# A change to a kernel

A Trainium2 kernel in Tile for eight cores. Each change is traced through the code before it is run; then its result is given, and at the end why.

## The inputs

From the reference program:

~~~python
kernel_name = 'mk_adaln_d2_jaxref_r8_3ee3b4'
~~~

The reference program's inputs, by name, type and shape, before any split over the cores:

~~~text
L0_attn_x: bfloat16 [1, 2048, 256]
L0_attn_Wq: bfloat16 [256, 256]
L0_attn_bq: bfloat16 [256]
L0_attn_Wk: bfloat16 [256, 256]
L0_attn_bk: bfloat16 [256]
L0_attn_Wv: bfloat16 [256, 256]
L0_attn_bv: bfloat16 [256]
L0_ffn_router_w: bfloat16 [8, 256]
L0_ffn_gate_w: bfloat16 [8, 256, 176]
L0_ffn_up_w: bfloat16 [8, 256, 176]
L0_ffn_down_w: bfloat16 [8, 176, 256]
L0_ffn_s_gate_w: bfloat16 [256, 352]
L0_ffn_s_gate_b: bfloat16 [352]
L0_ffn_s_up_w: bfloat16 [256, 352]
L0_ffn_s_up_b: bfloat16 [352]
L0_ffn_s_down_w: bfloat16 [352, 256]
L0_ffn_s_down_b: bfloat16 [256]
L0_c: bfloat16 [1, 256]
L0_wmod: bfloat16 [256, 1536]
L1_attn_A_l: bfloat16 [32, 32]
L1_attn_r_l: bfloat16 [1]
L1_attn_B_l: bfloat16 [32, 32]
L1_attn_C_l: bfloat16 [32, 32]
L1_ffn_weight: bfloat16 [256, 256]
L1_ffn_bias: bfloat16 [256]
L1_c: bfloat16 [1, 256]
L1_wmod: bfloat16 [256, 1536]
~~~

## The kernel

This version passes the check below. Parts that the changes do not touch are left out, as marked.

~~~python
import numpy as np
import concourse.bass as bass
import concourse.tile as tile
from concourse import mybir
F32 = mybir.dt.float32
BF = mybir.dt.bfloat16
ALU = mybir.AluOpType
ACT = mybir.ActivationFunctionType
AX = mybir.AxisListType
ET = mybir.EngineType
LIMIT = float((4 * 64) ** 2)
P = 128
CORES = [list(range(8))]
def input_shard_spec():
    return {"L0_attn_x": (None, ("core_a", "core_b", "hbm"), None)}
class K:
    def __init__(self, tc, ins, outs):
        self.tc, self.nc, self.ins, self.out = tc, tc.nc, ins, outs[0]
    def early_loads(self):
        nc, ins, w = self.nc, self.ins, self.w
        warm = w.tile([P, 1], F32, name="warm")
        nc.vector.memset(warm[:], 0.0)
        self.xt = w.tile([P, 2, 256], BF, name="xt")
        nc.sync.dma_start(out=self.xt[:], in_=ins["L0_attn_x"][0].rearrange("(s p) f -> p s f", p=P))
        self.wmod = [w.tile([P, 2, 1536], BF, name=f"wmod{l}") for l in range(2)]
        self.wm = [ins[f"L{l}_wmod"].rearrange("(k p) f -> p k f", p=P) for l in range(2)]
        self.c = [w.tile([P, 2], BF, name=f"c{l}") for l in range(2)]
# ... lines 28 to 30 left out
        def wload(name, key):
            t = w.tile([P, 2, 256], BF, name=name)
            nc.sync.dma_start(out=t[:], in_=ins[key].rearrange("(k p) f -> p k f", p=P))
            return t
        def col(key):
            t = w.tile([P, 2], BF, name=key + "_c")
            nc.sync.dma_start(out=t[:], in_=ins[key].rearrange("(k p) -> p k", p=P))
            return t
# ... lines 39 to 42 left out
        self.mhalf = w.tile([P, 2], F32, name="mhalf")
        nc.gpsimd.memset(self.mhalf[:], -0.5)
        self.ones = w.tile([P, P], BF, name="ones")
        nc.gpsimd.memset(self.ones[:], 1.0)
        self.idb = w.tile([P, P], BF, name="idb")
        nc.gpsimd.affine_select(out=self.idb[:], in_=self.ones[:], pattern=[[1, P]], compare_op=ALU.is_equal, fill=0.0, base=0, channel_multiplier=-1)
        junk = self.op.tile([P, 512], F32, tag="O", name="junk")
        for _ in range(34):
            nc.tensor.matmul(out=junk[:, 0:128], lhsT=self.ones[:], rhs=self.ones[:], start=True, stop=True)
        d = w.tile([P, 2, 4], BF, name="m4d")
        nc.gpsimd.affine_select(out=d[:], in_=self.ones[:, 0:8].rearrange("p (a i) -> p a i", a=2), pattern=[[-64, 2], [-16, 4]], compare_op=ALU.is_ge, fill=0.0, base=0, channel_multiplier=1)
        e = w.tile([P, 2, 4], BF, name="m4e")
        nc.gpsimd.affine_select(out=e[:], in_=d[:], pattern=[[64, 2], [16, 4]], compare_op=ALU.is_ge, fill=0.0, base=15, channel_multiplier=-1)
        m4 = w.tile([P, 4], BF, name="m4s")
        nc.gpsimd.tensor_tensor(out=m4[:], in0=e[:, 0, :], in1=e[:, 1, :], op=ALU.add)
        self.m4 = w.tile([P, 4, P], BF, name="m4")
        nc.vector.tensor_copy(out=self.m4[:], in_=m4[:].unsqueeze(2).to_broadcast([P, 4, P]))
        self.vk = w.tile([P, 2, 273], BF, name="vk")
        nc.gpsimd.memset(self.vk[:], 1.0)
        self.vmine = self.vk[:, :, 0:272].rearrange("p t (h d) -> p t h d", h=16)
        hd = w.tile([P, 8], BF, name="hd0")
        nc.gpsimd.affine_select(out=hd[:], in_=self.ones[:, 0:8], pattern=[[-16, 8]], compare_op=ALU.is_ge, fill=0.0, base=0, channel_multiplier=1)
        self.heads = w.tile([P, 8], BF, name="heads")
        nc.gpsimd.affine_select(out=self.heads[:], in_=hd[:], pattern=[[16, 8]], compare_op=ALU.is_ge, fill=0.0, base=15, channel_multiplier=-1)
        self.bkb, self.bqb = bk, bq
    def mid_loads(self):
        nc, ins, w = self.nc, self.ins, self.w
        nc.sync.dma_start(out=self.wmod[0][:, :, 512:1536], in_=self.wm[0][:, :, 512:1536])
        self.bv_r = self.row("L0_attn_bv")
        nc.sync.dma_start(out=self.c[1][:], in_=ins["L1_c"][0].rearrange("(k p) -> p k", p=P))
        self.rw = w.tile([8, 256], BF, name="rw")
        nc.sync.dma_start(out=self.rw[:], in_=ins["L0_ffn_router_w"][:, :])
    def row(self, key, n=256):
        t = self.w.tile([P, n], BF, name=key + "_r")
        self.nc.sync.dma_start(out=t[:], in_=self.ins[key].rearrange("(o f) -> o f", o=1).to_broadcast([P, n]))
        return t
    def late_loads(self):
        nc, ins, w = self.nc, self.ins, self.w
# ... lines 81 to 83 left out
        self.abc = w.tile([32, 3, 32], BF, name="abc")
# ... lines 85 to 87 left out
        self.fw = w.tile([P, 2, 256], BF, name="fw")
# ... lines 89 to 95 left out
        self.sel = w.tile([8, 11, P], BF, name="sel")
# ... lines 97 to 100 left out
        self.flag = w.tile([P, 1], F32, name="flag")
        nc.sync.dma_start(out=self.flag[:], in_=fld[bass.ds(self.pid, 1), :].rearrange("o p -> p o"))
        nc.sync.dma_start(out=self.gw[:, :, 1408:1760], in_=ins["L0_ffn_s_gate_w"].rearrange("(k p) i -> p k i", p=P))
        nc.sync.dma_start(out=self.uw[:, :, 1408:1760], in_=ins["L0_ffn_s_up_w"].rearrange("(k p) i -> p k i", p=P))
        nc.sync.dma_start(out=self.sb[0:1, 0, 0:352], in_=ins["L0_ffn_s_gate_b"].rearrange("(o f) -> o f", o=1))
        nc.sync.dma_start(out=self.sb[0:1, 1, 0:352], in_=ins["L0_ffn_s_up_b"].rearrange("(o f) -> o f", o=1))
        gw = ins["L0_ffn_gate_w"].rearrange("e (k p) i -> p k e i", p=P)
        uw = ins["L0_ffn_up_w"].rearrange("e (k p) i -> p k e i", p=P)
        for k in range(2):
            nc.sync.dma_start(out=self.gw[:, k, 0:1408].rearrange("p (e i) -> p e i", e=8), in_=gw[:, k])
            nc.sync.dma_start(out=self.uw[:, k, 0:1408].rearrange("p (e i) -> p e i", e=8), in_=uw[:, k])
    def dw_load(self):
        nc, ins = self.nc, self.ins
        nc.sync.dma_start(out=self.dw[:, 0:11, :], in_=ins["L0_ffn_down_w"].rearrange("e i f -> (e i) f").rearrange("(c p) f -> p c f", p=P))
        sd = ins["L0_ffn_s_down_w"]
        nc.sync.dma_start(out=self.dw[:, 11:13, :], in_=sd[0:256, :].rearrange("(c p) f -> p c f", p=P))
        nc.sync.dma_start(out=self.dw[0:96, 13, :], in_=sd[256:352, :])
    def pads(self):
        nc, w = self.nc, self.w
        self.gw = w.tile([P, 2, 1792], BF, name="gw")
        self.uw = w.tile([P, 2, 1792], BF, name="uw")
        self.dw = w.tile([P, 14, 256], BF, name="dw")
        self.sb = w.tile([P, 2, 384], BF, name="sbias")
        nc.gpsimd.memset(self.sb[:], 0.0)
        nc.gpsimd.memset(self.gw[:, :, 1760:1792], 0.0)
        nc.gpsimd.memset(self.uw[:, :, 1760:1792], 0.0)
        nc.gpsimd.memset(self.dw[96:128, 13, :], 0.0)
        self.idf = w.tile([P, P], F32, name="idf")
        nc.gpsimd.tensor_copy(out=self.idf[:], in_=self.idb[:])
        self.cb = [w.tile([P, 14, P], BF, name=f"cb{T}") for T in range(2)]
        for T in range(2):
            nc.gpsimd.memset(self.cb[T][:, 11:14, :], 0.5)
    def mod_prep(self, l):
        nc, w = self.nc, self.w
        c = self.c[l]
        th = w.tile([P, 2], F32, name=f"mt{l}")
        nc.scalar.activation(out=th[:], in_=c[:], func=ACT.Tanh, scale=0.5)
        nc.gpsimd.tensor_scalar(out=th[:], in0=th[:], scalar1=1.0, scalar2=0.5, op0=ALU.add, op1=ALU.mult)
        s = w.tile([P, 2], F32, name=f"ms{l}")
        nc.gpsimd.tensor_tensor(out=s[:], in0=th[:], in1=c[:], op=ALU.mult)
        hl = w.tile([P, 2, 2], BF, name=f"mhl{l}")
        nc.gpsimd.tensor_copy(out=hl[:, :, 0], in_=s[:])
        nc.gpsimd.tensor_tensor(out=hl[:, :, 1], in0=s[:], in1=hl[:, :, 0], op=ALU.subtract)
        return hl
    def mod_cols(self, l, hl, blocks, name):
        nc, w = self.nc, self.w
        n = len(blocks)
        ps = self.misc([P, n, 2, 2], F32)
        for i, b in enumerate(blocks):
            for f in range(2):
# ... lines 151 to 153 left out
        o = w.tile([P, n, 2], F32, name=name)
# ... lines 155 to 157 left out
    def mod_bcast(self, l, hl):
        nc, w = self.nc, self.w
        hb = w.tile([P, 2, 2, P], BF, name=f"mhb{l}")
        nc.gpsimd.tensor_copy(out=hb[:], in_=hl[:].unsqueeze(3).to_broadcast([P, 2, 2, P]))
        return hb
    def mod_row(self, l, hb, b, nm, lo=True):
        nc, w = self.nc, self.w
        ps = self.misc([P, 256], F32)
        o = w.tile([P, 256], F32, name=nm)
        self.rows[nm] = o
# ... lines 168 to 177 left out
    def clamp_gate(self, t, name):
        nc, w = self.nc, self.w
        s = w.tile(list(t.shape), F32, name=name + "_s")
        nc.vector.tensor_scalar(out=s[:], in0=t, scalar1=0.0, scalar2=2.0, op0=ALU.is_ge, op1=ALU.mult)
        m = w.tile(list(t.shape), F32, name=name + "_m")
        nc.vector.scalar_tensor_tensor(out=m[:], in0=t, scalar=-1.0, in1=t, op0=ALU.mult, op1=ALU.max)
        nc.vector.tensor_scalar(out=m[:], in0=m[:], scalar1=0.25, scalar2=None, op0=ALU.max)
        o = w.tile(list(t.shape), F32, name=name)
        nc.vector.scalar_tensor_tensor(out=o[:], in0=s[:], scalar=-1.0, in1=m[:], op0=ALU.add, op1=ALU.mult)
        return o
    def stats(self, tiles, tag):
        nc, s = self.nc, self.s
        n = len(tiles)
        st = s.tile([P, n, 6], F32, tag=tag + "st", name=tag + "st")
        mv = s.tile([P, n, 2], F32, tag=tag + "mv", name=tag + "mv")
        for i in range(n):
            nc.vector.bn_stats(out=st[:, i, :], in_=tiles[i])
            nc.vector.bn_aggr(out=mv[:, i, :], in_=st[:, i, :])
        return mv, self.rstd(mv, n, tag)
    def rstd(self, mv, n, tag):
        nc, s = self.nc, self.s
        rs = s.tile([P, n], F32, tag=tag + "rs", name=tag + "rs")
        ve = s.tile([P, n], F32, tag=tag + "ve", name=tag + "ve")
        nc.vector.tensor_scalar(out=ve[:], in0=mv[:, :, 1], scalar1=1e-5, scalar2=None, op0=ALU.add)
        nc.gpsimd.tensor_tensor(out=rs[:], in0=ve[:], in1=self.mhalf[:, 0:n], op=ALU.pow)
        return rs
    def norm(self, out, in_, mv, rs, i):
        self.nc.vector.tensor_scalar(out=out, in0=in_, scalar1=mv[:, i, 0:1], scalar2=rs[:, i:i + 1], op0=ALU.subtract, op1=ALU.mult)
    def misc(self, shape, dt):
        return self.mp.tile(shape, dt, tag="m", name="misc")
    def big(self, shape, dt):
        return self.gp.tile(shape, dt, tag="g", name="big") if self.tail else self.sp.tile(shape, dt, tag="S", name="big")
    def prep(self):
        nc, s, w = self.nc, self.s, self.w
        self.xn = w.tile([P, 2, 256], BF, name="xn")
# ... lines 213 to 215 left out
        self.bk = w.tile([P, 2], F32, name="bkf")
        nc.gpsimd.tensor_copy(out=self.bk[:], in_=self.bkb[:])
        self.bq = w.tile([P, 2], F32, name="bqf")
        nc.gpsimd.tensor_copy(out=self.bq[:], in_=self.bqb[:])
        pt = [self.big([P, 256], BF) for _ in range(2)]
        for i in range(2):
            self.norm(self.xn[:, i, :], self.xt[:, i, :], mv, rs, i)
            for c in range(2):
                nc.tensor.transpose(out=pt[c][:, i * P:(i + 1) * P], in_=self.xn[:, i, c * P:(c + 1) * P], identity=self.idb[:])
        hT = w.tile([P, 2, 256], BF, name="hT")
        nc.vector.tensor_scalar(out=hT[:, 0, :], in0=pt[0][:], scalar1=m0c[:, 1, 0:1], scalar2=m0c[:, 0, 0:1], op0=ALU.mult, op1=ALU.add)
        nc.scalar.activation(out=hT[:, 1, :], in_=pt[1][:], func=ACT.Identity, scale=m0c[:, 1, 1:2], bias=m0c[:, 0, 1:2])
        self.kmine = w.tile([P, 2, 2, P], BF, name="kmine")
        qt = w.tile([P, 2, 256], BF, name="qt")
        self.Q = [[w.tile([P, 4, P], BF, name=f"Q{T}{c}") for c in range(2)] for T in range(2)]
        def proj(ps, wt, fo):
            for k in range(2):
                nc.tensor.matmul(out=ps, lhsT=wt[:, k, fo * P:(fo + 1) * P], rhs=hT[:, k, :], start=(k == 0), stop=(k == 1))
        def expand(eng, T, c):
            eng.tensor_tensor(out=self.Q[T][c][:], in0=qt[:, c, T * P:(T + 1) * P].unsqueeze(1).to_broadcast([P, 4, P]),
                              in1=self.m4[:], op=ALU.mult)
        pk = [self.misc([P, 256], F32) for _ in range(2)]
        pq = [self.op.tile([P, 512], F32, tag="O", name="pq") for _ in range(2)]
        for fo in range(2):
# ... lines 240 to 245 left out
        def values():
            for t in range(2):
                pv = self.misc([P, 256], F32)
                for k in range(2):
                    nc.tensor.matmul(out=pv[:], lhsT=hT[:, k, t * P:(t + 1) * P], rhs=self.wv[:, k, :], start=(k == 0), stop=(k == 1))
                nc.vector.tensor_copy(out=self.vmine[:, t, :, 0:16], in_=pv[:].rearrange("p (h d) -> p h d", d=16))
        def norms(t, out):
            sq = s.tile([P, 2, 256], BF, tag="sq", name="sq")
            nc.vector.tensor_tensor(out=sq[:] if t is qt else sq[:].rearrange("p c (j t) -> p j c t", j=2), in0=t[:], in1=t[:], op=ALU.mult)
            yield
            ps = self.misc([8, 2, 256], F32)
            for c in range(2):
                nc.tensor.matmul(out=ps[:, c, :], lhsT=self.heads[:], rhs=sq[:, c, :], start=True, stop=True)
            nc.vector.tensor_reduce(out=out, in_=ps[:], axis=AX.X, op=ALU.max)
        def rest():
# ... lines 261 to 271 left out
            self.qm = w.tile([8, 2], F32, name="qmax")
# ... lines 273 to 279 left out
    def exchange(self):
        nc, w, tc = self.nc, self.w, self.tc
        self.ek = w.tile([P, 8, 512], BF, name="ek")
        self.ev = w.tile([P, 8, 546], BF, name="ev")
        self.every = w.tile([32, 8, 256], BF, name="every")
        self.evo = [w.tile([P, 8, 256], BF, name=f"evo{T}") for T in range(2)]
        self.ccx = tc.collective(replica_groups=CORES, shared_outs=[self.ek[:], self.ev[:], self.every[:], self.evo[0][:], self.evo[1][:]], sems=5)
        cc = self.cc = self.ccx.__enter__()
        self.bcast(0, self.ek, self.kmine[:].rearrange("p j c t -> p (j c t)"))
        self.values()
    def own_slot(self):
        nc = self.nc
        nc.sync.dma_start(out=self.ek[:, bass.ds(self.pid, 1), :], in_=self.ek[:, 7:8, :])
        nc.sync.dma_start(out=self.ev[:, bass.ds(self.pid, 1), :], in_=self.ev[:, 7:8, :])
    def kv(self, slot, j):
        if slot < 0:
            return (lambda c: self.kmine[:, j, c, :]), (lambda h: self.vmine[:, j, h, :])
        kk = self.ek[:, slot, :].rearrange("p (j c t) -> p j c t", j=2, c=2)
        vv = self.ev[:, slot, :].rearrange("p (j d) -> p j d", j=2)[:, :, 0:272].rearrange("p j (h d) -> p j h d", h=16)
        return (lambda c: kk[:, j, c, :]), (lambda h: vv[:, j, h, :])
    def scores(self, st):
        nc, T, c = self.nc, st["T"], st["c"]
        kf, st["vf"] = self.kv(st["slot"], st["j"])
        S = st["S"] = self.sp.tile([P, 8, P], F32, tag="S", name="S")
        for n in (2, 4) if self.idle else (4,):
            for i in range(2):
                rows = slice(64 * i, 64 * i + 64)
                nc.tensor.matmul(out=S[:, 4 * i:4 * i + n, :], lhsT=kf(c)[rows], rhs=self.Q[T][c][rows, 0:n, :], start=True, stop=True, skip_group_check=True)
    def exp(self, st):
        pe = st["pe"] = self.s.tile([P, 8, P], BF, tag="pexp", name="pexp", bufs=4)
        self.nc.scalar.activation(out=pe[:], in_=st["S"][:], func=ACT.Exp, scale=0.25)
    def av(self, st):
        nc, T, c = self.nc, st["T"], st["c"]
        if st["first"]:
            self.O[T] = self.op.tile([P, 512], F32, tag="O", name="O")
        O = self.O[T][:, 0:272].rearrange("p (h d) -> p h d", h=16)
        for i in range(8):
            nc.tensor.matmul(out=O[:, 8 * c + i, :], lhsT=st["pe"][:, i, :], rhs=st["vf"](8 * c + i),
                             start=(st["first"] and i == 0), stop=st["last"], skip_group_check=True)
        if st["last"]:
            if T == 1:
# ... lines 321 to 325 left out
    def pump(self):
        self.cols = 0
        for g in list(self.bg):
            if g[1] > 1:
                g[1] -= 1
                continue
            try:
                g[1] = next(g[0]) or 1
            except StopIteration:
                self.bg.remove(g)
        self.idle = self.cols < 200
    def attention(self, steps):
# ... lines 338 to 340 left out
        for i in range(n):
# ... lines 342 to 358 left out
            if nxt:
                self.exp(nxt)
        self.spin(2, False)
        self.av(steps[-1])
    def bound(self):
        nc, s, w = self.nc, self.s, self.w
        km = s.tile([8, 2], F32, tag="km", name="km")
# ... lines 366 to 368 left out
        kx = s.tile([8, 1], F32, tag="kx", name="kx")
        nc.vector.tensor_reduce(out=kx[:], in_=km[:], axis=AX.X, op=ALU.max)
        yield 2
        px = self.misc([1, 8], F32)
        nc.tensor.transpose(out=px[:], in_=kx[:], identity=self.idf[0:8, 0:8])
        mx = s.tile([1, 1], F32, tag="kmx", name="kmx")
        nc.vector.tensor_reduce(out=mx[:], in_=px[:], axis=AX.X, op=ALU.max)
        flag = w.tile([1, 1], mybir.dt.int32, name="unsafe")
# ... lines 377 to 379 left out
    def guard(self, pending):
        nc, s, w, tc = self.nc, self.s, self.w, self.tc
        rv, self.unsafe = self.unsafe, None
        with tc.If(rv > 0):
            nc.vector.tensor_copy(out=self.ek[:, 7, :], in_=self.kmine[:].rearrange("p j c t -> p (j c t)"))
            nc.vector.tensor_copy(out=self.ev[:, 7, :], in_=self.vk[:].rearrange("p j d -> p (j d)"))
            mx = w.tile([P, 2, 2, 2, 4, P], BF, name="gmx")
            acc = s.tile([P, 2, 272], F32, tag="hid", name="gacc")
# ... lines 388 to 392 left out
            def fetch(n):
                kc = s.tile([P, 2, P], BF, tag="uc2", name="gkc")
                nc.gpsimd.tensor_copy(out=kc[:], in_=ek[:, bass.ds(n, 1), :].rearrange("p o (c t) -> p (o c) t", c=2))
                return kc
            def scores(kc, T, c, g):
                S = self.misc([P, 4, P], F32)
                rows = slice(64 * g, 64 * g + 64)
                nc.tensor.matmul(out=S[:], lhsT=kc[rows, c, :], rhs=self.Q[T][c][rows, :, :], start=True, stop=True)
                return S
            with tc.For_i(0, 16) as n:
                kc = fetch(n)
                for T, c, g in combos:
                    S = scores(kc, T, c, g)
                    nc.vector.tensor_tensor(out=mx[:, T, c, g], in0=S[:], in1=mx[:, T, c, g], op=ALU.max)
            for T, c, g in combos:
                row = s.tile([1, 4, P], BF, tag="sg4", name="grow")
                nc.gpsimd.tensor_reduce(out=row[:], in_=mx[:, T, c, g], axis=AX.C, op=ALU.max)
                pb = self.misc([P, 4, P], F32)
                nc.tensor.matmul(out=pb[:], lhsT=self.ones[0:1, :], rhs=row[:], start=True, stop=True)
                nc.vector.tensor_copy(out=mx[:, T, c, g], in_=pb[:])
            with tc.For_i(0, 16) as n:
                kc = fetch(n)
                vc = s.tile([P, 16, 17], BF, tag="gvc", name="gvc", bufs=1)
                nc.gpsimd.tensor_copy(out=vc[:].rearrange("p h d -> p (h d)"), in_=ev[:, bass.ds(n, 1), 0:272].rearrange("p o d -> p (o d)"))
                for T, c, g in combos:
                    S = scores(kc, T, c, g)
                    pf = s.tile([P, 4, P], F32, tag="th4", name="gpf")
                    nc.vector.tensor_tensor(out=pf[:], in0=S[:], in1=mx[:, T, c, g], op=ALU.subtract)
                    pe = s.tile([P, 4, P], BF, tag="sg4", name="gpe")
                    nc.scalar.activation(out=pe[:], in_=pf[:], func=ACT.Exp, scale=0.25)
                    po = self.misc([P, 4, 17], F32)
                    h = 8 * c + 4 * g
                    for i in range(4):
                        nc.tensor.matmul(out=po[:, i, :], lhsT=pe[:, i, :], rhs=vc[:, h + i, :], start=True, stop=True)
                    a = acc[:, T, 17 * h:17 * h + 68]
                    nc.vector.tensor_tensor(out=a, in0=a, in1=po[:].rearrange("p h d -> p (h d)"), op=ALU.add)
            for T in range(2):
                O = acc[:, T, :].rearrange("p (h d) -> p h d", h=16)
                rec = s.tile([P, 16], F32, tag="rec16", name="grec")
                nc.vector.reciprocal(out=rec[:], in_=O[:, :, 16])
                t = s.tile([P, 16, 16], F32, tag="att16", name="gatt")
# ... lines 434 to 446 left out
    def a(self):
        next(self.first, None)
    def finish_half(self, T, c):
        nc, s, w = self.nc, self.s, self.w
        O = self.O[T][:, 0:272].rearrange("p (h d) -> p h d", h=16)
        if c != 1:
            self.x1[T] = w.tile([P, 256], F32, name=f"x1_{T}")
            self.st1[T] = w.tile([P, 1 if c is None else 2, 6], F32, name=f"st1_{T}")
# ... lines 455 to 457 left out
        rec = s.tile([P, n], F32, tag=f"rec{n}", name="rec")
        nc.vector.reciprocal(out=rec[:], in_=O[:, hs, 16])
        t = s.tile([P, n, 16], F32, tag=f"att{n}", name="att")
# ... lines 461 to 465 left out
    def ffn(self, T, tail):
# ... lines 467 to 469 left out
        mv = s.tile([P, 1, 2], F32, tag="fmv", name="fmv")
        nc.vector.bn_aggr(out=mv[:, 0, :], in_=self.st1[T][:])
        rs = self.rstd(mv, 1, "f")
        if tail:
            self.a()
        xn = s.tile([P, 256], F32, tag="fxn", name="fxn")
        self.norm(xn[:], x1[:], mv, rs, 0)
        x1s = w.tile([P, 256], F32, name=f"x1s_{T}")
        if tail:
            self.spin(11, False)
        else:
            nc.gpsimd.tensor_tensor(out=x1s[:], in0=x1[:], in1=self.R3[:], op=ALU.add)
            yield 4
        pt = [self.misc([P, P], F32) for _ in range(2)]
        hf = s.tile([P, 2, P], F32, tag="hf", name="hf")
        hb = s.tile([P, 2, P], BF, tag="hb", name="hb")
        self.cols += 256
        for c in range(2):
            nc.tensor.transpose(out=pt[c][:], in_=xn[:, c * P:(c + 1) * P], identity=self.idf[:])
        for c in range(2):
            sc, bi = self.m0c2[:, 1, c:c + 1], self.m0c2[:, 0, c:c + 1]
            if tail and c == 1:
                nc.scalar.activation(out=hf[:, c, :], in_=pt[c][:], func=ACT.Identity, scale=sc, bias=bi)
            else:
                nc.vector.tensor_scalar(out=hf[:, c, :], in0=pt[c][:], scalar1=sc, scalar2=bi, op0=ALU.mult, op1=ALU.add)
            if tail:
                nc.vector.tensor_copy(out=hb[:, c, :], in_=hf[:, c, :])
        if tail:
            self.spin(3)
            self.a()
            nc.gpsimd.tensor_tensor(out=x1s[:], in0=x1[:], in1=self.R3[:], op=ALU.add)
        else:
            nc.vector.tensor_copy(out=hb[:], in_=hf[:])
            yield 2
        hid = s.tile([P, 14, P], BF, tag="hid", name="hid")
        cn = s.tile([P, 8], F32, tag="cn", name="cn")
        cb = self.cb[T]
        def logits():
            pl = self.misc([P, 8], F32)
            self.cols += 256
            for c in range(2):
                nc.tensor.matmul(out=pl[:], lhsT=hf[:, c, :], rhs=self.rT[:, c, :], start=(c == 0), stop=(c == 1))
            return pl
        def route(pl):
            lg = s.tile([P, 8], F32, tag="lg", name="lg")
            nc.vector.tensor_copy(out=lg[:], in_=pl[:])
            mx = s.tile([P, 8], F32, tag="mx", name="mx")
            nc.vector.max(out=mx[:], in_=lg[:])
            dl = s.tile([P, 8], F32, tag="dl", name="dl")
            nc.vector.tensor_scalar(out=dl[:], in0=lg[:], scalar1=mx[:, 0:1], scalar2=None, op0=ALU.subtract)
            return lg, mx, dl
        def route2(lg, mx, dl):
            el = s.tile([P, 8], F32, tag="el", name="el")
            nc.scalar.activation(out=el[:], in_=dl[:], func=ACT.Exp)
            ce = s.tile([P, 8], F32, tag="ce", name="ce")
            den = s.tile([P, 1], F32, tag="den", name="den")
            nc.vector.scalar_tensor_tensor(out=ce[:], in0=lg[:], scalar=mx[:, 1:2], in1=el[:], op0=ALU.is_ge, op1=ALU.mult, accum_out=den[:])
            rd = s.tile([P, 1], F32, tag="rd", name="rd")
            nc.vector.reciprocal(out=rd[:], in_=den[:])
            nc.vector.tensor_scalar(out=cn[:], in0=ce[:], scalar1=rd[:], scalar2=None, op0=ALU.mult)
        def route_t():
            pc = self.misc([8, P], F32)[:] if tail else self.op.tile([8, 512], F32, tag="O", name="pc")[:, 0:P]
            nc.tensor.transpose(out=pc, in_=cn[:], identity=self.idf[:])
            cT = s.tile([8, P], BF, tag="cT", name="cT")
            nc.vector.tensor_copy(out=cT[:], in_=pc)
            return cT
        def select(a, n, cT):
            pb = self.misc([P, n, P], F32) if tail else self.op.tile([P, 4, P], F32, tag="O", name="pb")[:, 0:n, :]
            for j in range(n):
                nc.tensor.matmul(out=pb[:, j, :], lhsT=self.sel[:, a + j, :], rhs=cT[:], start=True, stop=True)
            if tail:
                return pb
            nc.vector.tensor_copy(out=cb[:, a:a + n, :], in_=pb)
        def scale(a, n, pb):
            nc.scalar.copy(out=cb[:, a:a + n, :], in_=pb[:])
            nc.vector.tensor_tensor(out=hid[:, a:a + n, :], in0=hid[:, a:a + n, :], in1=cb[:, a:a + n, :], op=ALU.mult)
        def gate_up(ch, pg, pu, halves=(0, 1)):
            sh = ch >= 11
            self.cols += 256 * len(halves)
            for u in halves:
                wt, ps = ((self.gw, pg), (self.uw, pu))[u]
                for k in range(2):
                    nc.tensor.matmul(out=ps, lhsT=wt[:, k, ch * P:(ch + 1) * P], rhs=hb[:, k, :], start=(k == 0), stop=(k == 1 and not sh))
                if sh:
                    nc.tensor.matmul(out=ps, lhsT=self.sb[:, u, (ch - 11) * P:(ch - 10) * P], rhs=self.ones[:], start=False, stop=True)
        def act(a, n, pg, pu, between=None):
            m = 4 if tail else 2
            th = s.tile([P, n, P], F32, tag=f"th{m}", name="th")
            nc.scalar.activation(out=th[:], in_=pg, func=ACT.Tanh, scale=0.5)
            uc = s.tile([P, n, P], BF, tag=f"uc{m}", name="uc")
            if tail:
                nc.scalar.copy(out=uc[:], in_=pu)
            sg = s.tile([P, n, P], BF, tag=f"sg{m}", name="sg")
            nc.vector.scalar_tensor_tensor(out=sg[:], in0=th[:], scalar=1.0, in1=pg, op0=ALU.add, op1=ALU.mult)
            if between:
                between()
            if tail and a == 11:
                nc.vector.scalar_tensor_tensor(out=hid[:, a:a + n, :], in0=sg[:], scalar=0.5, in1=uc[:], op0=ALU.mult, op1=ALU.mult)
            elif tail:
                nc.vector.tensor_tensor(out=hid[:, a:a + n, :], in0=sg[:], in1=uc[:], op=ALU.mult)
            else:
                nc.vector.tensor_tensor(out=uc[:], in0=sg[:], in1=pu, op=ALU.mult)
                nc.gpsimd.tensor_tensor(out=hid[:, a:a + n, :], in0=uc[:], in1=cb[:, a:a + n, :], op=ALU.mult)
        def down(pd, ch, i):
            self.cols += 256
            nc.tensor.matmul(out=pd, lhsT=hid[:, ch, :], rhs=self.dw[:, ch, :], start=(i == 0), stop=(i == 13))
        pd = self.op.tile([P, 512], F32, tag="O", name="pd")[:, 0:256] if tail else None
        if tail:
            done, cts = 0, []
            def group(a, n):
                pg, pu = self.big([P, 4, P], F32), self.big([P, 4, P], F32)
                for u in range(2):
                    for j in range(n):
                        gate_up(a + j, pg[:, j, :], pu[:, j, :], (u,))
                return pg[:, 0:n, :], pu[:, 0:n, :]
            def down_group(a, n):
                nonlocal done
                for ch in range(a, a + n):
                    down(pd, ch, done)
                    done += 1
            pl = logits()
            g11 = group(11, 3)
            route2(*route(pl))
            g0 = group(0, 4)
            act(11, 3, *g11, between=lambda: cts.append(route_t()))
            (cT,) = cts
            pb = select(0, 4, cT)
            act(0, 4, *g0)
            scale(0, 4, pb)
            g4 = group(4, 4)
            down_group(11, 3)
            self.a()
            self.spin(1)
            pb = select(4, 4, cT)
            act(4, 4, *g4)
            scale(4, 4, pb)
            g8 = group(8, 3)
            self.a()
            down_group(0, 4)
            self.spin(2)
            pb = select(8, 3, cT)
            act(8, 3, *g8)
            self.a()
            scale(8, 3, pb)
            self.a()
            down_group(4, 4)
            down_group(8, 3)
            self.spin(1)
        else:
            tiles = {}
            def chunk(ch):
                a = ch - ch % 2
                if ch % 2 == 0:
                    tiles[a] = self.misc([P, 2, 2, P], F32)
                gate_up(ch, tiles[a][:, 0, ch % 2, :], tiles[a][:, 1, ch % 2, :])
            def pair(a):
                act(a, 2, tiles[a][:, 0], tiles[a][:, 1])
            chunk(12)
            yield 1
            rt = route(logits())
            yield 1
            chunk(13)
            yield 1
            route2(*rt)
            pair(12)
            chunk(0)
            yield 1
            chunk(1)
            cT = route_t()
            yield 1
            chunk(2)
            select(0, 4, cT)
            yield 1
            pair(0)
            chunk(3)
            yield 1
            chunk(4)
            select(4, 4, cT)
            yield 1
            pair(2)
            chunk(5)
            yield 1
            chunk(6)
            select(8, 3, cT)
            yield 1
            pair(4)
            chunk(7)
            yield 1
            chunk(8)
            yield 1
            pair(6)
            chunk(9)
            yield 1
            chunk(10)
            yield 1
            pair(8)
            chunk(11)
            yield 1
            pd = self.op.tile([P, 512], F32, tag="O", name="pd")[:, 0:256]
            order = [12, 13] + list(range(12))
            for i, ch in enumerate(order):
                down(pd, ch, i)
                if i == 1:
                    pair(10)
                if i == 5:
                    pc = self.misc([P, 2, 256], F32)
                    self.cols += 1024
                    for k in range(2):
                        for c in range(2):
                            nc.tensor.matmul(out=pc[:, k, :], lhsT=self.m1b[:, k, c, :], rhs=self.bw[:, c, :], start=(c == 0), stop=(c == 1))
                    self.R4s = w.tile([P, 256], F32, name="R4s")
                    self.C4 = w.tile([P, 256], F32, name="C4")
                    nc.vector.tensor_tensor(out=self.R4s[:], in0=pc[:, 0, :], in1=self.R4[:], op=ALU.add)
                    nc.vector.tensor_copy(out=self.C4[:], in_=pc[:, 1, :])
                if i % 3 == 1:
                    yield 1
            self.a_down = True
            while not self.tail:
                yield 1
        x2 = w.tile([P, 256], F32, name=f"x2_{T}")
        nc.vector.tensor_tensor(out=x2[:], in0=pd, in1=x1s[:], op=ALU.add)
        if T == 0:
            yield from self.mix_first(x2)
        else:
            self.mix_rest(x2)
    def mix_first(self, x2):
        nc, s, w = self.nc, self.s, self.w
        mv, rs = self.stats([x2[:]], "f")
        yield 1
        xn = s.tile([P, 256], BF, tag="fxm", name="fxm")
        self.norm(xn[:], x2[:], mv, rs, 0)
        hm = s.tile([P, 256], F32, tag="hm", name="hm")
        nc.gpsimd.tensor_tensor(out=hm[:], in0=xn[:], in1=self.cap1[:], op=ALU.mult)
        h3 = w.tile([P, 256], BF, name="h3")
        nc.gpsimd.tensor_tensor(out=h3[:], in0=hm[:], in1=self.sa1[:], op=ALU.add)
        self.bcast(2, self.every, h3[0:32, :])
        yield 1
        b3 = w.tile([P, 256], F32, name="b3_0")
        xg = s.tile([P, 256], F32, tag="fxg", name="fxg")
        nc.gpsimd.tensor_tensor(out=b3[:], in0=x2[:], in1=self.G2[:], op=ALU.add)
        nc.gpsimd.tensor_tensor(out=xg[:], in0=xn[:], in1=self.G1[:], op=ALU.mult)
        nc.gpsimd.tensor_tensor(out=b3[:], in0=b3[:], in1=xg[:], op=ALU.add)
        mh = w.tile([P, 2, P], BF, name="mh")
        pm = self.misc([P, 2, P], F32)
        for c in range(2):
            nc.tensor.matmul(out=pm[:, c, :], lhsT=h3[:, c * P:(c + 1) * P], rhs=self.MT[:], start=True, stop=True)
        nc.scalar.copy(out=mh[:], in_=pm[:])
        uw = s.tile([32, 2, 256], BF, tag="uw32", name="uw32")
        pu = self.misc([32, 2, 256], F32)
        for i in range(2):
            nc.tensor.matmul(out=pu[:, i, :], lhsT=self.abcT[:, 1 + i, :], rhs=self.every[:, 0, :], start=True, stop=True)
        nc.vector.tensor_copy(out=uw[:], in_=pu[:])
        yield 1
        att = w.tile([P, 2, 256], BF, name="att1")
        attr = self.attr = w.tile([P, 2, 256], BF, name="attr")
        rel = s.tile([P, 2, 256], BF, tag="gvc", name="rel", bufs=1)
        ps = self.misc([P, 2, 256], F32)
        for c in range(2):
            nc.tensor.matmul(out=ps[:, c, :], lhsT=uw[:, 0, c * P:(c + 1) * P], rhs=uw[:, 1, :], start=True, stop=True)
        nc.scalar.activation(out=rel[:], in_=ps[:], func=ACT.Relu)
        for c in range(2):
            nc.vector.scalar_tensor_tensor(out=attr[:, c, :], in0=ps[:, c, :], scalar=0.0, in1=self.rga[c][:], op0=ALU.max, op1=ALU.mult)
        for c in range(2):
            nc.gpsimd.tensor_tensor(out=att[:, c, :], in0=rel[:, c, :], in1=(self.ga1, self.ga1z)[c][:], op=ALU.mult)
        yield 1
        pc = self.misc([P, 2, 256], F32)
        for i in range(2):
            for c in range(2):
                nc.tensor.matmul(out=pc[:, i, :], lhsT=self.m1b[:, 2 + i, c, :], rhs=attr[:, c, :], start=(c == 0), stop=(c == 1))
        ag = s.tile([P, 2, 256], F32, tag="th4", name="ag")
        nc.scalar.copy(out=ag[:], in_=pc[:])
        nc.gpsimd.tensor_tensor(out=self.GC[:], in0=ag[:, 1, :], in1=self.G1[:], op=ALU.add)
        nc.gpsimd.tensor_tensor(out=self.G2r[:], in0=ag[:, 0, :], in1=self.G2[:], op=ALU.add)
        yield 1
        pa = self.misc([P, 256], F32)
        for c in range(2):
            nc.tensor.matmul(out=pa[:], lhsT=mh[:, c, :], rhs=att[:, c, :], start=(c == 0), stop=(c == 1))
        x3 = w.tile([P, 256], F32, name="x3_0")
        nc.vector.tensor_tensor(out=x3[:], in0=pa[:], in1=b3[:], op=ALU.add)
        mv, rs = self.stats([x3[:]], "f")
        yield 1
        nm = s.tile([P, 1], F32, tag="nm", name="nm")
        nc.vector.scalar_tensor_tensor(out=nm[:], in0=mv[:, 0, 0:1], scalar=-1.0, in1=rs[:], op0=ALU.mult, op1=ALU.mult)
        xn = s.tile([P, 256], BF, tag="fxb", name="fxb")
        nc.scalar.activation(out=xn[:], in_=x3[:], func=ACT.Identity, scale=rs[:, 0:1], bias=nm[:, 0:1])
        x3s = w.tile([P, 256], F32, name="x3s_0")
        nc.gpsimd.tensor_tensor(out=x3s[:], in0=x3[:], in1=self.R4[:], op=ALU.add)
        yield 1
        pt = self.big([P, 2, P], BF)
        hb = s.tile([P, 2, P], BF, tag="hb", name="hb4")
        for c in range(2):
            nc.tensor.transpose(out=pt[:, c, :], in_=xn[:, c * P:(c + 1) * P], identity=self.idb[:])
        for c in range(2):
            nc.scalar.activation(out=hb[:, c, :], in_=pt[:, c, :], func=ACT.Identity, scale=self.m1c[:, 1, c:c + 1], bias=self.m1c[:, 0, c:c + 1])
        yield 1
        po = self.big([P, 256], F32)
        for c in range(2):
            nc.tensor.matmul(out=po[:], lhsT=hb[:, c, :], rhs=self.bw[:, c, :], start=(c == 0), stop=(c == 1))
        fin = w.tile([P, 256], BF, name="fin0")
        nc.vector.tensor_tensor(out=fin[:], in0=po[:], in1=x3s[:], op=ALU.add)
        self.gather(0, fin)
    def scaled_t(self, x, b, tag):
        nc = self.nc
        pt = [self.misc([P, P], F32) for _ in range(2)]
        o = self.s.tile([P, 2, P], BF, tag=tag, name=tag)
        for c in range(2):
            nc.tensor.transpose(out=pt[c][:], in_=x[:, c * P:(c + 1) * P], identity=self.idf[:])
        nc.scalar.mul(out=o[:, 1, :], in_=pt[1][:], mul=self.m1c[:, b, 1:2])
        nc.vector.tensor_scalar(out=o[:, 0, :], in0=pt[0][:], scalar1=self.m1c[:, b, 0:1], scalar2=None, op0=ALU.mult)
        return o
    def mix_rest(self, x2):
        nc, s, w = self.nc, self.s, self.w
        st = s.tile([P, 6], F32, tag="fst", name="fst")
        mv = s.tile([P, 1, 2], F32, tag="fmv", name="fmv")
        nc.vector.bn_stats(out=st[:], in_=x2[:])
        D = s.tile([P, 256], F32, tag="fxg", name="fxg")
        nc.gpsimd.tensor_tensor(out=D[:], in0=x2[:], in1=self.G1[:], op=ALU.mult)
        mh = self.scaled_t(x2, 5, "hb")
        nc.vector.bn_aggr(out=mv[:, 0, :], in_=st[:])
        rs = self.rstd(mv, 1, "f")
        b3 = w.tile([P, 256], F32, name="b3_1")
        nc.gpsimd.tensor_tensor(out=b3[:], in0=x2[:], in1=self.G2r[:], op=ALU.add)
        pa = self.misc([P, 256], F32)
        for c in range(2):
            nc.tensor.matmul(out=pa[:], lhsT=mh[:, c, :], rhs=self.attr[:, c, :], start=(c == 0), stop=(c == 1))
        self.spin(2)
        self.a()
        nc.vector.scalar_tensor_tensor(out=D[:], in0=self.GC[:], scalar=mv[:, 0, 0:1], in1=D[:], op0=ALU.mult, op1=ALU.subtract)
        self.a()
        nc.vector.tensor_tensor(out=D[:], in0=pa[:], in1=D[:], op=ALU.subtract)
        x3 = w.tile([P, 256], F32, name="x3_1")
        nc.vector.scalar_tensor_tensor(out=x3[:], in0=D[:], scalar=rs[:, 0:1], in1=b3[:], op0=ALU.mult, op1=ALU.add)
        self.last(1, x3)
    def last(self, T, x3):
        nc, s, w = self.nc, self.s, self.w
        st = s.tile([P, 6], F32, tag="fst", name="fst")
        mv = s.tile([P, 1, 2], F32, tag="fmv", name="fmv")
        nc.vector.bn_stats(out=st[:], in_=x3[:])
        hb = self.scaled_t(x3, 1, "hb")
        nc.vector.bn_aggr(out=mv[:, 0, :], in_=st[:])
        rs = self.rstd(mv, 1, "f")
        x3s = w.tile([P, 256], F32, name=f"x3s_{T}")
        nc.gpsimd.tensor_tensor(out=x3s[:], in0=x3[:], in1=self.R4s[:], op=ALU.add)
        po = self.misc([P, 256], F32)
        for c in range(2):
            nc.tensor.matmul(out=po[:], lhsT=hb[:, c, :], rhs=self.bw[:, c, :], start=(c == 0), stop=(c == 1))
        E = s.tile([P, 256], F32, tag="fxg", name="E4")
        nc.vector.tensor_scalar(out=E[:], in0=self.C4[:], scalar1=mv[:, 0, 0:1], scalar2=None, op0=ALU.mult)
        self.a()
        nc.vector.tensor_tensor(out=E[:], in0=po[:], in1=E[:], op=ALU.subtract)
        fin = w.tile([P, 256], BF, name=f"fin{T}")
        nc.vector.scalar_tensor_tensor(out=fin[:], in0=E[:], scalar=rs[:, 0:1], in1=x3s[:], op0=ALU.mult, op1=ALU.add)
        self.gather(T, fin)
    def spin(self, n, late=True):
        if late and self.junk is None:
            self.junk = self.op.tile([P, 512], F32, tag="O", name="junk2")
        junk = self.junk if late else self.big([P, 512], F32)
        for _ in range(n):
            self.nc.tensor.matmul(out=junk[:], lhsT=self.ones[:], rhs=self.gw[:, 0, 0:512], start=True, stop=True)
    def bcast(self, i, every, src):
        sem = self.cc.sems[i]
        self.cc.remote_dma_broadcast_einops(every[:], src, remote_sem=sem, repeat="R p f -> S p R f")
        self.cc.wait_inc(sem, 16, acquire=[every[:]])
    def gather(self, T, fin):
        self.bcast(3 + T, self.evo[T], fin[:])
        o = self.out[0].rearrange("(r t p) f -> t p r f", t=2, p=P)
        self.nc.sync.dma_start(out=o[T], in_=self.evo[T][:])
    def late_prep(self, hl0):
        nc, w, s = self.nc, self.w, self.s
        self.rows = {}
        hb = self.mod_bcast(0, hl0)
        hl = self.mod_prep(1)
        hb1 = self.mod_bcast(1, hl)
        self.pads()
        yield 1
        yield from self.mod_row(0, hb, 2, "ga0r")
        self.ga0 = self.clamp_gate(self.rows["ga0r"][:], "ga0")
        yield from self.mod_row(0, hb, 0, "sa0", False)
        yield from self.mod_row(0, hb, 1, "ca0", False)
        sa, ca = self.rows["sa0"], self.rows["ca0"]
        R1 = w.tile([P, 256], F32, name="R1")
        R2 = w.tile([P, 256], F32, name="R2")
        nc.vector.scalar_tensor_tensor(out=R1[:], in0=ca[:], scalar=1.0, in1=self.ga0[:], op0=ALU.add, op1=ALU.mult)
        nc.vector.tensor_tensor(out=R2[:], in0=sa[:], in1=self.bv_r[:], op=ALU.add)
        nc.vector.tensor_tensor(out=R2[:], in0=R2[:], in1=self.ga0[:], op=ALU.mult)
        self.base = [w.tile([P, 256], F32, name=f"base{T}") for T in range(2)]
        for T in range(2):
            b = self.base[T]
            nc.gpsimd.tensor_tensor(out=b[:], in0=self.xn[:, T, :], in1=R1[:], op=ALU.mult)
            nc.gpsimd.tensor_tensor(out=b[:], in0=b[:], in1=R2[:], op=ALU.add)
            nc.gpsimd.tensor_tensor(out=b[:], in0=b[:], in1=self.xt[:, T, :], op=ALU.add)
        yield from self.mod_row(0, hb, 5, "gb0r")
        self.gb0 = self.clamp_gate(self.rows["gb0r"][:], "gb0")
        self.m0c2 = self.mod_cols(0, hl0, [3, 4], "m0c2")
        yield 1
        pr = self.misc([P, 2, 8], BF)
        for c in range(2):
            nc.tensor.transpose(out=pr[:, c, :], in_=self.rw[:, c * P:(c + 1) * P], identity=self.idb[0:8, 0:8])
        self.rT = w.tile([P, 2, 8], F32, name="rT")
        nc.vector.tensor_copy(out=self.rT[:], in_=pr[:])
        yield 2
        c3 = self.mod_cols(1, hl, [3, 4, 5], "m1c3")
        yield 1
        c0 = self.mod_cols(1, hl, [0, 1], "m1c0")
        self.m1c = w.tile([P, 6, 2], F32, name="m1c")
# ... lines 875 to 877 left out
        self.m1b = w.tile([P, 4, 2, P], BF, name="m1b")
        nc.gpsimd.tensor_copy(out=self.m1b[:, 0:2], in_=self.m1c[:, 0:2, :].unsqueeze(3).to_broadcast([P, 2, 2, P]))
        nc.gpsimd.tensor_copy(out=self.m1b[:, 2:4], in_=self.m1c[:, 4:6, :].unsqueeze(3).to_broadcast([P, 2, 2, P]))
        yield 2
        self.clean = True
        yield 2
        self.clean = False
        yield from self.mod_row(1, hb1, 0, "sa1", False)
        self.sa1 = self.rows["sa1"]
        yield from self.mod_row(1, hb1, 1, "ca1", False)
        self.cap1 = w.tile([P, 256], F32, name="cap1")
        nc.vector.tensor_scalar(out=self.cap1[:], in0=self.rows["ca1"][:], scalar1=1.0, scalar2=None, op0=ALU.add)
        yield 1
        yield from self.mod_row(1, hb1, 2, "ga1r")
        self.ga1 = self.clamp_gate(self.rows["ga1r"][:], "ga1")
        yield 1
        self.G1 = w.tile([P, 256], F32, name="G1")
        self.G2 = w.tile([P, 256], F32, name="G2")
        nc.gpsimd.tensor_tensor(out=self.G1[:], in0=self.cap1[:], in1=self.ga1[:], op=ALU.mult)
        nc.gpsimd.tensor_tensor(out=self.G2[:], in0=self.sa1[:], in1=self.ga1[:], op=ALU.mult)
        self.ga1z = w.tile([P, 256], F32, name="ga1z")
        nc.gpsimd.affine_select(out=self.ga1z[:], in_=self.ga1[:], pattern=[[1, 256]], compare_op=ALU.not_equal, fill=0.0, base=-(127 * 256 + 255), channel_multiplier=256)
# ... lines 900 to 902 left out
        self.R4 = w.tile([P, 256], F32, name="R4")
        nc.gpsimd.tensor_tensor(out=self.R4[:], in0=self.fb_r[:], in1=gb1[:], op=ALU.mult)
        ab = w.tile([P, 2], F32, name="absum")
        nc.vector.tensor_reduce(out=ab[:], in_=self.fw[:], axis=AX.X, op=ALU.add, apply_absolute_value=True)
        al = w.tile([P, 2], F32, name="alpha")
        nc.vector.scalar_tensor_tensor(out=al[:], in0=ab[:], scalar=1.0 / 256.0, in1=gbc[:], op0=ALU.mult, op1=ALU.mult)
        sg = w.tile([P, 2, 256], BF, name="sgnw")
# ... lines 910 to 912 left out
        self.rf = w.tile([P, 1], F32, name="rf")
        nc.gpsimd.tensor_copy(out=self.rf[:], in_=self.r_r[:])
        self.abcT = w.tile([32, 3, 32], BF, name="abcT")
        nc.vector.transpose(out=self.abcT[:], in_=self.abc[:])
        yield 3
        pt = self.misc([P, 2, 2, P], BF)
        for k in range(2):
            for c in range(2):
                nc.tensor.transpose(out=pt[:, c, k, :], in_=sg[:, k, c * P:(c + 1) * P], identity=self.idb[:])
        self.bw = w.tile([P, 2, 256], BF, name="bwT")
        nc.vector.tensor_copy(out=self.bw[:].rearrange("p c (k o) -> p c k o", k=2), in_=pt[:])
        self.rga = [w.tile([P, 256], F32, name=f"rga{c}") for c in range(2)]
        nc.gpsimd.tensor_scalar(out=self.rga[0][:], in0=self.ga1[:], scalar1=self.rf[:, 0:1], scalar2=None, op0=ALU.mult)
        nc.gpsimd.tensor_scalar(out=self.rga[1][:], in0=self.ga1z[:], scalar1=self.rf[:, 0:1], scalar2=None, op0=ALU.mult)
        self.G2r = w.tile([P, 256], F32, name="G2r")
        self.GC = w.tile([P, 256], F32, name="GC")
        mt = w.tile([P, P], BF, name="MTA")
        nf = w.tile([P, 1], F32, name="nflag")
        nc.vector.tensor_scalar(out=nf[:], in0=self.flag[:], scalar1=-1.0, scalar2=1.0, op0=ALU.mult, op1=ALU.add)
        nc.vector.tensor_scalar(out=mt[:], in0=self.idf[:], scalar1=self.rf[:, 0:1], scalar2=nf[:, 0:1], op0=ALU.mult, op1=ALU.mult)
        nc.vector.scalar_tensor_tensor(out=mt[0:32, 0:32], in0=self.abcT[:, 0, :], scalar=self.flag[0:32, 0:1], in1=mt[0:32, 0:32], op0=ALU.mult, op1=ALU.add)
        self.MT = mt
    def down_prep(self):
        nc, w = self.nc, self.w
        self.R3 = w.tile([P, 256], F32, name="R3")
        nc.gpsimd.tensor_tensor(out=self.R3[:], in0=self.sdb_r[:], in1=self.gb0[:], op=ALU.mult)
        for ch in range(14):
            nc.vector.tensor_tensor(out=self.dw[:, ch, :], in0=self.dw[:, ch, :], in1=self.gb0[:], op=ALU.mult)
            yield 1
    def run(self):
        tc, nc = self.tc, self.nc
        with tc.sbuf_pool(name="w", bufs=1) as self.w, tc.sbuf_pool(name="s", bufs=2) as self.s, \
# ... lines 945 to 960 left out
            def start_a():
                self.bg.append([self.ffn(0, False), 1])
            steps = []
            own = [(-1, j) for j in range(2)]
            rem = [(s, j) for s in range(7) for j in range(2)]
            for T, ks, first, last, done in ((1, own, True, False, None), (0, own, True, False, None), (0, rem, False, True, start_a), (1, rem, False, True, None)):
                for i, (slot, j) in enumerate(ks):
                    for c in range(2):
                        steps.append(dict(T=T, slot=slot, j=j, c=c, first=(first and i == 0 and c == 0), last=(last and i == len(ks) - 1), done=done))
            self.late, self.late_at = late, 5
            self.a_down = False
            self.idle, self.cols, self.unsafe, self.clean = True, 0, None, False
            self.tail, self.junk = False, None
            self.attention(steps)
            (self.first,) = [g[0] for g in self.bg]
            while not self.a_down:
                next(self.first)
            self.tail = True
            sp.__exit__(None, None, None)
            with tc.psum_pool(name="gp", bufs=4, reuse_waits="tile") as self.gp:
                for _ in self.ffn(1, True):
                    pass
                for _ in self.first:
                    pass
            self.ccx.__exit__(None, None, None)
def kernel(tc, ins, outs):
    K(tc, ins, outs).run()
~~~

## The check

Each version is built for the chip and then run in the instruction-level simulator with its race detector on. The run must end, and the outputs must be finite and agree with the reference within bounds. A version can fail by a data race, a semaphore race, a deadlock, NaN or inf, wrong values, a read of memory that it has not written, or a refusal by the build. The simulator fills memory that was never written with NaN and refuses most reads of bytes that still belong to an earlier tile. Tile gives a tile its slot at its first write; tiles of one tag take their slots in the order in which the code first writes them, while other ready work may be reordered; a deadlock over slots is found when the kernel is built.

## Change 1, to the kernel above

~~~diff
--- before.py
+++ after.py
@@ -595,21 +595,20 @@
             (cT,) = cts
             pb = select(0, 4, cT)
             act(0, 4, *g0)
+            self.a()
             scale(0, 4, pb)
             g4 = group(4, 4)
             down_group(11, 3)
             self.a()
-            self.spin(1)
             pb = select(4, 4, cT)
             act(4, 4, *g4)
             scale(4, 4, pb)
             g8 = group(8, 3)
+            self.spin(1)
+            down_group(0, 4)
             self.a()
-            down_group(0, 4)
-            self.spin(2)
             pb = select(8, 3, cT)
             act(8, 3, *g8)
-            self.a()
             scale(8, 3, pb)
             self.a()
             down_group(4, 4)
@@ -699,9 +698,9 @@
         xn = s.tile([P, 256], BF, tag="fxm", name="fxm")
         self.norm(xn[:], x2[:], mv, rs, 0)
         hm = s.tile([P, 256], F32, tag="hm", name="hm")
-        nc.gpsimd.tensor_tensor(out=hm[:], in0=xn[:], in1=self.cap1[:], op=ALU.mult)
+        nc.vector.tensor_tensor(out=hm[:], in0=xn[:], in1=self.cap1[:], op=ALU.mult)
         h3 = w.tile([P, 256], BF, name="h3")
-        nc.gpsimd.tensor_tensor(out=h3[:], in0=hm[:], in1=self.sa1[:], op=ALU.add)
+        nc.vector.tensor_tensor(out=h3[:], in0=hm[:], in1=self.sa1[:], op=ALU.add)
         self.bcast(2, self.every, h3[0:32, :])
         yield 1
         b3 = w.tile([P, 256], F32, name="b3_0")
@@ -713,12 +712,12 @@
         pm = self.misc([P, 2, P], F32)
         for c in range(2):
             nc.tensor.matmul(out=pm[:, c, :], lhsT=h3[:, c * P:(c + 1) * P], rhs=self.MT[:], start=True, stop=True)
-        nc.scalar.copy(out=mh[:], in_=pm[:])
         uw = s.tile([32, 2, 256], BF, tag="uw32", name="uw32")
         pu = self.misc([32, 2, 256], F32)
         for i in range(2):
             nc.tensor.matmul(out=pu[:, i, :], lhsT=self.abcT[:, 1 + i, :], rhs=self.every[:, 0, :], start=True, stop=True)
-        nc.vector.tensor_copy(out=uw[:], in_=pu[:])
+        nc.scalar.copy(out=uw[:], in_=pu[:])
+        nc.scalar.copy(out=mh[:], in_=pm[:])
         yield 1
         att = w.tile([P, 2, 256], BF, name="att1")
         attr = self.attr = w.tile([P, 2, 256], BF, name="attr")
@@ -741,7 +740,7 @@
         nc.gpsimd.tensor_tensor(out=self.GC[:], in0=ag[:, 1, :], in1=self.G1[:], op=ALU.add)
         nc.gpsimd.tensor_tensor(out=self.G2r[:], in0=ag[:, 0, :], in1=self.G2[:], op=ALU.add)
         yield 1
-        pa = self.misc([P, 256], F32)
+        pa = self.big([P, 256], F32)
         for c in range(2):
             nc.tensor.matmul(out=pa[:], lhsT=mh[:, c, :], rhs=att[:, c, :], start=(c == 0), stop=(c == 1))
         x3 = w.tile([P, 256], F32, name="x3_0")
~~~

### Trace

1. The diff, hunk by hunk.
 - Tail of `ffn(1, True)`: one `self.a()` goes in between `act(0, 4, *g0)` and `scale(0, 4, pb)`. `spin(1)` before `select(4, 4, cT)` goes. `spin(1)` replaces `spin(2)` and comes before `down_group(0, 4)`. The `a()` between `act(8, …)` and `scale(8, …)` goes. This touches tags "m", "g", "O", "th4".
 - `mix_first`: `hm` and `h3` move from gpsimd to vector.
 - `uw` is evacuated by scalar rather than vector, and the `mh` copy moves below it. Tag "m" holds `pm` and `pu`.
 - `pa` moves from tag "m" to tag "g" (`bufs=4`).

2. How many generator steps run before `mix_rest`? New calls: after `rstd`; after `spin(3)`; after `act(0,4)`; after `down_group(11, 3)`; after `down_group(0, 4)`; after `scale(8,3)`. That is six; the old code also had six. Segments: 1 `x2` and stats, 2 `h3` and `bcast(2)`, 3 `mh`/`uw`, 4 `attr`/`att`, 5 `GC`/`G2r`, 6 `x3`. `mix_rest` reads `self.attr`, `self.GC`, `self.G2r`, written in segments 4 and 5. Segments 7 and 8 still fall in `mix_rest`, 9 in `last`. No name or value is read early.

3. Does the new third `a()` leave too many "m" tiles live? The buffer count sits in the left-out part of `run`; `scaled_t` holds two `pt` tiles at once, so take the tight count, two. In code order `pb = select(0, 4, cT)` is live until `nc.scalar.copy(out=cb[:, a:a + n, :], in_=pb[:])`, which now follows segment 3. Segment 3 writes `pm`, then `pu`, and both evacuations follow the `pu` matmuls. So at the first write of `pu` three tiles are live in code order: `pb`, `pm`, `pu`. With two slots `pu` must wait.

4. Can that wait end? One way is `nc.scalar.copy(out=mh[:], in_=pm[:])`: it needs only the `pm` matmuls (`h3`, `self.MT`) and `mh`, a tile of pool w. It does not read `pu` or `uw`, so although it is written after the `uw` copy on scalar, it is ready work that may go first. The other is the `cb` copy of `scale`, which needs only `pb`. Neither depends on `pu`, and neither writes a tile that waits for an "m" slot. First writes stay in order `pb`, `pm`, `pu`, `ps`. The order can cost time but holds no dependency cycle; the question closes on the `mh` copy.

5. The remaining "m" sequence: `ps` (segment 4), `pb` for 4..7, `pc` (segment 5, after `scale(4, 4, pb)`), `pb` for 8..10, then in `mix_rest` the two `pt` tiles of `scaled_t` and `pa`, and in `last` two more `pt` tiles and `po`. Each has its readers before the second next tile: `rel` and `attr` read `ps`, `ag` reads `pc`. `ps` needs `uw`, which needs `pu` and the broadcast, all earlier. Closed.

6. Tag "g" with four slots: the spin tile, then pairs g11, g0, g4, g8, then `pa`, `pt`, `po`. At `pa` the previous four are g4 and g8, and g4 has been read by `act(4, 4, *g4)`. `pa` is read by the `x3` add. `pt` and `po` follow. `pa` is 1 KiB per partition, inside one bank, with `start=(c == 0)` opening its own group. All uses precede the exit of `gp`. Closed.

7. Tag "th4", pool s with two buffers: th for 11, 0, 4, then `ag`, then th for 8. `ag` used to come last. `ag` is read by the `GC` and `G2r` adds, and th for 4 by `sg`; nothing waits on a later tile. Tags "fst", "fmv", "hb" and "fxg" keep their relative order. Closed.

8. Spins: `self.junk` is still created by `spin(3)`, before `pd`'s first write at `down_group(11, 3)`. `pd` of T=0 is read by `x2` in segment 1, so "O" has room. Junk values are never read; fewer spins change only timing. `pd` still counts 3+4+4+3 = 14 chunks, `start` at 0 and `stop` at 13.

9. Vector operands: `xn` BF, `cap1` F32, `hm` F32, `sa1` F32, `h3` BF, all SBUF and whole tiles from partition 0, so the different-quadrant hang in the Trainium skill's Vector page does not arise. `self.bcast(2, self.every, h3[0:32, :])` reads `h3` after its tracked write.

10. Scalar reading `pu` [32, 2, 256] F32 from PSUM into BF SBUF is legal by the Trainium skill's PSUM page. `pu` reads `self.every` after `wait_inc(sem, 16, acquire=[every[:]])`; the send needs only this core's `h3`, so cores do not wait in a ring. The semaphore and its count are unchanged.

11. Weighing: the riskiest new access is the first write of `pu` with `pb` and `pm` both held; the independent `mh` copy frees a slot. No other step left a fault. The forecast is a pass, with a slot deadlock as the residual risk.

Verdict before the run: it passes the check (chance of passing: 85 in 100).

### Result

The version deadlocked.

~~~text
concourse.bass_interp.DeadlockException: Deadlock detected!
Tile misc_2086 (needed by I-2087, InstMatmult from kernel.py::718) is waiting for a slot of tag 'm' of pool 'mp' (bufs=2); all of that tag's slots are held by misc_2064, misc_2082.
If the tiles on a line above must be live at the same time, raise bufs= for their tag or give some of them another tag.
Core 0, ins I-2088, InstMatmult from kernel.py::718 deadlocked waiting for instruction I-2087, InstMatmult from kernel.py::718 to start in instruction I-2088
Core 0, ins I-2089, InstTensorCopy from kernel.py::719 deadlocked waiting for instruction I-2088, InstMatmult from kernel.py::718 to complete in instruction I-2089
Core 0, ins I-2089, InstTensorCopy from kernel.py::719 deadlocked waiting for instruction I-2087, InstMatmult from kernel.py::718 to complete in instruction I-2089
Core 0, ins I-2090, InstTensorCopy from kernel.py::720 deadlocked waiting for instruction I-2089, InstTensorCopy from kernel.py::719 to start in instruction I-2090
Core 0, ins I-2091, InstTensorCopy from kernel.py::544 deadlocked waiting for instruction I-2090, InstTensorCopy from kernel.py::720 to start in instruction I-2091
Core 0, ins I-2092, InstTensorTensor from kernel.py::545 deadlocked waiting for instruction I-2091, InstTensorCopy from kernel.py::544 to complete in instruction I-2092
Core 0, ins I-2095, InstMatmult from kernel.py::552 deadlocked waiting for instruction I-2088, InstMatmult from kernel.py::718 to start in instruction I-2095
Core 0, ins I-2096, InstMatmult from kernel.py::552 deadlocked waiting for instruction I-2095, InstMatmult from kernel.py::552 to start in instruction I-2096
Core 0, ins I-2097, InstMatmult from kernel.py::552 deadlocked waiting for instruction I-2096, InstMatmult from kernel.py::552 to start in instruction I-2097
Core 0, ins I-2098, InstMatmult from kernel.py::552 deadlocked waiting for instruction I-2096
~~~

## Trying a fix

Tag "m" has two slots. The message has misc_2064 and misc_2082 holding them: by code order pb of select(0, 4, cT), then pm. misc_2086 is pu, needed by I-2087, its first matmul at line 718. pb is freed by scale's copy I-2091 (line 544), pm by the mh copy I-2090 (720). But I-2091 waits for I-2090 to start, I-2090 for the uw copy I-2089 (719), and I-2089 for the pu matmuls I-2087 and I-2088. Step 4 let mh overtake uw; the message shows scalar keeping their order. Moving mh below uw, with the new self.a() before scale, closed this ring. One reader of pb or pm must come ahead of uw on scalar. The mh copy before pu's first write supplies that, keeping the earlier segment 3 and uw on scalar. The message's last line is cut.

~~~diff
--- before.py
+++ after.py
@@ -713,4 +713,5 @@
         for c in range(2):
             nc.tensor.matmul(out=pm[:, c, :], lhsT=h3[:, c * P:(c + 1) * P], rhs=self.MT[:], start=True, stop=True)
+        nc.scalar.copy(out=mh[:], in_=pm[:])
         uw = s.tile([32, 2, 256], BF, tag="uw32", name="uw32")
         pu = self.misc([32, 2, 256], F32)
@@ -718,5 +719,4 @@
             nc.tensor.matmul(out=pu[:, i, :], lhsT=self.abcT[:, 1 + i, :], rhs=self.every[:, 0, :], start=True, stop=True)
         nc.scalar.copy(out=uw[:], in_=pu[:])
-        nc.scalar.copy(out=mh[:], in_=pm[:])
         yield 1
         att = w.tile([P, 2, 256], BF, name="att1")
~~~

The mh copy needs only the pm matmuls, so it frees pm's slot for pu while pb stays live; scalar then runs uw and the cb copy. After that ps, pb, pc, pb and the two pt tiles each find a slot whose readers stand earlier in the code. No tile, byte or count is added. Left over is a later wait hidden by this one, on tag "g" or "th4"; recounting both shows no ring, so a pass is likely. Chance of passing: 88 in 100.

The patched version passed the check.

The run confirms that the wait over tag "m" is gone and that none followed it; the patched version was not run on a chip. The patch cures the fault, giving up the place of the `mh` copy below `uw`. The cause's "must come ahead of uw on scalar" is too strong: with `uw` back on vector, as before the change, no `uw` copy would stand before the `mh` copy on scalar.

## Why change 1 failed

The rule that decides the case comes from the message: a tag's next tile starts only when a slot is freed, and where an engine's order is fixed, as scalar's is here, its later copy waits for its earlier one to start. When the release of every slot of the tag stands behind the waiting tile's own reader, none of them is freed.

In the passing kernel segment 3 ran after `scale(0, 4, pb)`, the `mh` copy stood before `pu`, and `uw` was copied on vector.

On a chip. The build stops while the instructions are being ordered, so no program exists and nothing reaches a chip.

On a chip. The build stops while the instructions are being ordered, so no program exists and nothing reaches a chip.

The trace in hindsight. Step 4 went wrong. Step 3 had the place, the count of two and the three live tiles. Step 4 then wrote that the `mh` copy "is ready work that may go first", while the message shows scalar keeping its order.

Step 4 also said that the `cb` copy "needs only `pb`", leaving out its place on the scalar queue. Writing out that queue in code order shows the cycle. The diff itself made it, by running segment 3 before `scale(0, 4, pb)` and by moving the `uw` copy to scalar ahead of the `mh` copy; by the printed order, either alone leaves a slot that frees before `pu` needs it.

Step 11's "frees a slot" repeats the error. Step 8's "so "O" has room" rests on a buffer count that is not printed. The first run stopped before it could test the values of step 2 and the slots of steps 5, 6 and 7; the patched version passed with the lines they cover unchanged. No second fault showed.

To carry over. When a change moves a generator step between a tile's write and its last read, reorders such reads on one engine, or moves one to another engine, list each affected engine's reads in code order with the tiles held, and require that a slot can free without waiting for a read of the waiting tile. Where an engine's order is fixed, as here, a hoped-for reordering does not close such a wait.
